# A change to a kernel

A Trainium2 kernel in Tile for eight cores. Each change is traced through the code before it is run; then its result is given, and at the end why.

## The inputs

From the reference program:

~~~python
kernel_name = 'mk_flamingo_gated_d2_seqx_r4_02be8a'
~~~

The reference program's inputs, by name, type and shape, before any split over the cores:

~~~text
x: bfloat16 [4, 512, 256]
ctx_1024: bfloat16 [4, 64, 256]
g_xattn: bfloat16 [2]
g_ffn: bfloat16 [2]
L0_xattn_Wq: bfloat16 [256, 256]
L0_xattn_Wk: bfloat16 [256, 256]
L0_xattn_Wv: bfloat16 [256, 256]
L0_xattn_Wo: bfloat16 [256, 256]
L0_ffn_gate_w: bfloat16 [8, 256]
L0_ffn_W1: bfloat16 [8, 256, 1024]
L0_ffn_b1: bfloat16 [8, 1024]
L0_ffn_W2: bfloat16 [8, 1024, 256]
L0_ffn_b2: bfloat16 [8, 256]
L0_ffn_sW1: bfloat16 [256, 1024]
L0_ffn_sb1: bfloat16 [1024]
L0_ffn_sW2: bfloat16 [1024, 256]
L0_ffn_sb2: bfloat16 [256]
L1_xattn_Wq: bfloat16 [256, 256]
L1_xattn_bq: bfloat16 [256]
L1_xattn_Wk: bfloat16 [256, 256]
L1_xattn_bk: bfloat16 [256]
L1_xattn_Wv: bfloat16 [256, 256]
L1_xattn_bv: bfloat16 [256]
L1_xattn_ln_gamma: bfloat16 [256]
L1_xattn_ln_beta: bfloat16 [256]
L1_ffn_Wr: bfloat16 [256, 8]
L1_ffn_W1: bfloat16 [8, 256, 1024]
L1_ffn_b1: bfloat16 [8, 1024]
L1_ffn_W2: bfloat16 [8, 1024, 256]
L1_ffn_b2: bfloat16 [8, 256]
~~~

## The kernel

This version passes the check below. Parts that the changes do not touch are left out, as marked.

~~~python
import concourse.bass as bass
import concourse.tile as tile
from concourse import mybir
from concourse.replica_groups import get_cc_xor_peer_info
F32 = mybir.dt.float32
BF = mybir.dt.bfloat16
U32 = mybir.dt.uint32
ALU = mybir.AluOpType
ACT = mybir.ActivationFunctionType
AX = mybir.AxisListType
I32 = mybir.dt.int32
PE, AC = mybir.EngineType.PE, mybir.EngineType.Activation
NE = 8
NB = 11
NS = 8
EPS = 1e-5
WARM0 = 16
def input_shard_spec():
    return {
        "x": (("core_a", "core_b"), "hbm", None),
        "ctx_1024": (("core_a", "core_b"), None, None),
    }
def kernel(tc, ins, outs):
# ... lines 24 to 26 left out
    with ExitStack() as st:
        cp = st.enter_context(tc.sbuf_pool(name="const", bufs=1))
        wk = st.enter_context(tc.sbuf_pool(name="work", bufs=2))
        hp = st.enter_context(tc.sbuf_pool(name="hid", bufs=3))
        ps = st.enter_context(tc.psum_pool(name="ps", bufs=1))
        def pst(shape, dt, tag, bufs):
            return ps.tile(shape, dt, name=tag, tag=tag, bufs=bufs)
        ones = cp.tile([128, 256], BF, name="ones")
        nc.vector.memset(ones[:], 1.0)
        def keep_warm(n):
            p = pst([128, 256], F32, "Y", 2)
            for _ in range(n):
                nc.tensor.matmul(p[:], lhsT=ones[:, 0:128], rhs=ones[:], start=True, stop=True)
        keep_warm(WARM0)
        ident = cp.tile([128, 128], BF, name="ident")
# ... lines 42 to 44 left out
        gt = cp.tile([128, 4], BF, name="gt")
        nc.gpsimd.dma_start(out=gt[:, 0:2], in_=ins["g_xattn"][None, :].to_broadcast([128, 2]))
        x_bf = cp.tile([128, 2, 256], BF, name="x_bf")
        ctx_sb = cp.tile([64, 256], BF, name="ctx_sb")
        def loadw(nm, eng):
            t = cp.tile([128, 2, 256], BF, name=nm, tag="wnat", bufs=4)
            eng.dma_start(out=t[:], in_=ins[nm].rearrange("(k p) d -> p k d", p=128))
            return t
# ... lines 53 to 58 left out
        sW = cp.tile([128, 8, 512], BF, name="sW", tag="t8")
# ... lines 60 to 64 left out
        rowsB = cp.tile([128, 128], BF, name="rowsB")
# ... lines 66 to 69 left out
        b1 = [cp.tile([8, 1024], BF, name=f"b1_{l}") for l in range(2)]
        b2 = [cp.tile([9, 256], BF, name=f"b2_{l}") for l in range(2)]
        wall = {}
        def loadall(l, u):
            wall[l, u] = t = cp.tile([128, 8, 2048], BF, name=f"wall_{l}_{u}")
            if u == 1:
                nc.sync.dma_start(out=t[:].rearrange("p e (k f) -> p (e k) f", k=2),
                                  in_=ins[f"L{l}_ffn_W1"].rearrange("e (k p) f -> p (e k) f", p=128))
            else:
                nc.sync.dma_start(out=t[:].rearrange("p e (c d) -> p (e c) d", c=8),
                                  in_=ins[f"L{l}_ffn_W2"].rearrange("e (c p) d -> p (e c) d", p=128))
# ... lines 81 to 89 left out
        bkb = cp.tile([64, 256], BF, name="bkb")
        nc.sync.dma_start(out=bkb[:], in_=ins["L1_xattn_bk"][None, :].to_broadcast([64, 256]))
        bvb = cp.tile([64, 256], BF, name="bvb")
        nc.sync.dma_start(out=bvb[:], in_=ins["L1_xattn_bv"][None, :].to_broadcast([64, 256]))
        gam = cp.tile([128, 256], BF, name="gam")
        nc.sync.dma_start(out=gam[:], in_=ins["L1_xattn_ln_gamma"][None, :].to_broadcast([128, 256]))
        bet = cp.tile([128, 256], BF, name="bet")
        nc.sync.dma_start(out=bet[:], in_=ins["L1_xattn_ln_beta"][None, :].to_broadcast([128, 256]))
        wr = cp.tile([128, 2, 8], BF, name="wr")
# ... lines 99 to 104 left out
        iota8 = cp.tile([128, 8], F32, name="iota8")
        nc.gpsimd.iota(iota8[:], pattern=[[1, 8]], base=0, channel_multiplier=0, allow_small_or_imprecise_dtypes=True)
        iotaP = cp.tile([128, 1], F32, name="iotaP")
        nc.gpsimd.iota(iotaP[:], pattern=[[0, 1]], base=0, channel_multiplier=1, allow_small_or_imprecise_dtypes=True)
        mhalf = cp.tile([128, 2], F32, name="mhalf")
        nc.gpsimd.memset(mhalf[:], -0.5)
        bm16 = cp.tile([128, 8, 16], F32, name="bm16")
        nc.gpsimd.memset(bm16[:], 1.0)
        nc.gpsimd.affine_select(out=bm16[:], in_=bm16[:], pattern=[[-16, 8], [0, 16]], compare_op=ALU.is_ge,
                                fill=0.0, base=0, channel_multiplier=1)
        nc.gpsimd.affine_select(out=bm16[:], in_=bm16[:], pattern=[[16, 8], [0, 16]], compare_op=ALU.is_ge,
                                fill=0.0, base=15, channel_multiplier=-1)
        iota128 = cp.tile([128, 128], BF, name="iota128")
        nc.gpsimd.iota(iota128[:], pattern=[[1, 128]], base=0, channel_multiplier=0, allow_small_or_imprecise_dtypes=True)
        iotaN = cp.tile([128, NB], F32, name="iotaN")
        nc.gpsimd.iota(iotaN[:], pattern=[[-128, NB]], base=2048, channel_multiplier=0, allow_small_or_imprecise_dtypes=True)
        iotaB = cp.tile([128, NB], F32, name="iotaB")
        nc.gpsimd.iota(iotaB[:], pattern=[[1, NB]], base=0, channel_multiplier=0, allow_small_or_imprecise_dtypes=True)
        upper = cp.tile([128, 128], BF, name="upper")
        nc.gpsimd.memset(upper[:], 1.0)
        nc.gpsimd.affine_select(out=upper[:], in_=upper[:], pattern=[[1, 128]], compare_op=ALU.is_gt,
                                fill=0.0, base=0, channel_multiplier=-1)
        DV = mybir.EngineType.DVE
        ordered = tc.manual_schedule(engines={PE, AC, DV})
        ordered.__enter__()
        warm = cp.tile([128, 1], F32, name="warm")
        nc.scalar.activation(warm[:], ones[:, 0:1], ACT.Gelu)
        tg = cp.tile([128, 4], F32, name="tg")
        tgh = cp.tile([128, 1], F32, name="tgh")
        def copy(eng, dst, src):
            (nc.vector.tensor_copy if eng == "v" else nc.scalar.copy)(dst, src)
        def transp(dst, src_list, eng, rows=128):
            n = len(src_list)
            p = pst([128, n, 128], BF, "tp", 2)
            for i, s in enumerate(src_list):
                nc.tensor.transpose(p[:, i, 0:rows], s, ident[0:rows, 0:rows])
            copy(eng, dst, p[:, :, 0:rows])
        def rstd(mv, nm):
            rs = cp.tile([128, 2], F32, name=f"rs_{nm}")
            ve = wk.tile([128, 2], F32, name="ve", tag="ve")
            nc.vector.tensor_scalar(ve[:], mv[:, :, 1], EPS, None, op0=ALU.add)
            nc.gpsimd.tensor_tensor(rs[:], ve[:], mhalf[:], op=ALU.pow)
            return rs
        def ln_stats(srcs, nm):
            mv = wk.tile([128, 2, 2], F32, name="mv", tag="mv")
            st6 = wk.tile([128, 2, 6], F32, name="bst", tag="bst")
            for i in range(2):
                nc.vector.bn_stats(st6[:, i, :], srcs[i])
            for i in range(2):
                nc.vector.bn_aggr(mv[:, i, :], st6[:, i, :])
            return mv, rstd(mv, nm)
        ctxT = cp.tile([128, 2, 64], BF, name="ctxT")
        transp(ctxT[:], [ctx_sb[:, 0:128], ctx_sb[:, 128:256]], "v", rows=64)
        def wT(w, e0, e1):
            t = cp.tile([128, 2, 256], BF, name="wT", tag="wT", bufs=3)
            for k in range(2):
                transp(t[:, k, :].rearrange("p (j o) -> p j o", j=2),
                       [w[:, j, 128 * k:128 * k + 128] for j in range(2)], e0 if k == 0 else e1)
            return t
        at16 = cp.tile([128, 8192], BF, name="at16", tag="t16")
        def proj(wt, tag):
            p = pst([128, 2, 64], F32, tag, 2)
            for j in range(2):
                for k in range(2):
                    nc.tensor.matmul(p[:, j, :], lhsT=wt[:, k, 128 * j:128 * j + 128], rhs=ctxT[:, k, :],
                                     start=(k == 0), stop=(k == 1))
            return p
        kbd, vbd = (at16[:, o:o + 1024].rearrange("p (j h s) -> p j h s", j=2, h=8) for o in (0, 1024))
        KW = at16[:, 2048:4096].rearrange("p (k j f) -> p k j f", k=2, j=2)
        VW = at16[:, 4096:6144].rearrange("p (q d) -> p q d", q=8)
        wk0T = wT(wk0, "v", "s")
        pk = proj(wk0T, "Y")
        mv, rs = ln_stats([x_bf[:, i, :] for i in range(2)], "a0")
# ... lines 178 to 182 left out
        vT = cp.tile([128, 2, 64], F32, name="vT")
# ... lines 184 to 187 left out
        xnk = cp.tile([128, 2, 256], BF, name="xn", tag="xn", bufs=2)
        xnT = cp.tile([128, 2, 256], BF, name="xnT", tag="xnT", bufs=2)
        for i in range(2):
            nc.vector.tensor_scalar(xnk[:, i, :], x_bf[:, i, :], mv[:, i, 0:1], rs[:, i:i + 1],
                                    op0=ALU.subtract, op1=ALU.mult)
        def make_KW(j):
            for k in range(2):
                p = pst([128, 512], F32, "A", 2)
                nc.tensor.matmul(p[:], lhsT=wq0[:, j, 128 * k:128 * k + 128], rhs=kbd[:, j].rearrange("p h s -> p (h s)"),
                                 start=True, stop=True)
                copy("v" if k == 0 else "s", KW[:, k, j, :], p[:])
# ... lines 199 to 204 left out
        vsum = cp.tile([128, 2], F32, name="vsum")
        nc.vector.tensor_reduce(vsum[:], vT[:], axis=AX.X, op=ALU.add)
        vsb = cp.tile([128, 2, 128], BF, name="vsb")
        nc.vector.tensor_copy(vsb[:], vsum[:, :, None].to_broadcast([128, 2, 128]))
        nc.vector.tensor_scalar(tgh[:], tg[:, 0:1], 0.5, None, op0=ALU.mult)
        sgT = cp.tile([128, 8, 256], BF, name="sgT", tag="h4")
        def scores(q):
            p = pst([128, 2, 256], F32, "A", 2)
            for u in range(2):
                pr = 2 * q + u
                j, hh = pr // 4, pr % 4
                for k in range(2):
                    nc.tensor.matmul(p[:, u, :], lhsT=KW[:, k, j, 128 * hh:128 * hh + 128], rhs=xnT[:, k, :],
                                     start=(k == 0), stop=(k == 1))
            nc.scalar.activation(sgT[:, 2 * q:2 * q + 2, :], p[:], ACT.Tanh, scale=0.125)
        def values(q):
            p = pst([128, 2, 256], F32, "Y", 2)
            for u in range(2):
                pr = 2 * q + u
                j, hh = pr // 4, pr % 4
                nc.tensor.matmul(p[:, u, :], lhsT=vbd[:, j].rearrange("p h s -> p (h s)")[:, 128 * hh:128 * hh + 128],
                                 rhs=wo0T[:, j, :], start=True, stop=True)
            nc.vector.tensor_scalar(VW[:, 2 * q:2 * q + 2, :], p[:], tgh[:], None, op0=ALU.mult)
        x1 = cp.tile([128, 2, 256], F32, name="x1", tag="xres", bufs=2)
        ao = [pst([128, 256], F32, "acc", 2) for i in range(2)]
        def attend(q):
            for pr in (2 * q, 2 * q + 1):
                for i in range(2):
                    nc.tensor.matmul(ao[i][:], lhsT=sgT[:, pr, 128 * i:128 * i + 128], rhs=VW[:, pr, :],
                                     start=(pr == 0), stop=(pr == 7))
# ... lines 235 to 246 left out
        xc = cp.tile([128, 2, 256], F32, name="xc", tag="xres", bufs=2)
# ... lines 248 to 250 left out
        bTs = cp.tile([128, 128], F32, name="bTs")
        gateT = cp.tile([128, 2, 8], BF, name="gateT")
        transp(bTs[:, None, :], [rowsB[:]], "s")
        nc.gpsimd.tensor_copy(gateT[:], bTs[:, 10:26].rearrange("p (k e) -> p k e", k=2))
        bqT = cp.tile([128, 2], BF, name="bqT")
# ... lines 256 to 259 left out
        keep_warm(8)
        def x_make0(i):
            nc.vector.tensor_tensor(x1[:, i, :], xc[:, i, :], ao[i][:], op=ALU.add)
        M1 = cp.tile([128, 2, 256], BF, name="M1")
        bqB = cp.tile([128, 256], F32, name="bqB")
        gamt = cp.tile([128, 256], F32, name="gamt")
        x1b = cp.tile([128, 2, 256], F32, name="x1b")
        def l1_context():
            wts = []
            for nm, w in (("wk1T", wk1), ("wv1T", wv1)):
                t = cp.tile([128, 2, 256], BF, name="wT", tag="wT", bufs=3)
                for k in range(2):
                    transp(t[:, k, :].rearrange("p (j o) -> p j o", j=2),
                           [w[:, j, 128 * k:128 * k + 128] for j in range(2)], "v")
                    yield
                wts.append(t)
            kv1 = []
            for nm, wt, bb in (("k1", wts[0], bkb), ("v1", wts[1], bvb)):
                p = pst([64, 256], F32, "tp", 2)
                for k in range(2):
                    nc.tensor.matmul(p[:], lhsT=ctxT[:, k, :], rhs=wt[:, k, :], start=(k == 0), stop=(k == 1))
                t = cp.tile([64, 256], BF, name=nm)
                nc.vector.tensor_tensor(t[:], p[:], bb[:], op=ALU.add)
                kv1.append(t)
                yield
            yield
            kvp = pst([128, 2, 128], F32, "tp", 2)
            for j in range(2):
                nc.tensor.matmul(kvp[:, j, :], lhsT=kv1[0][:, 128 * j:128 * j + 128], rhs=kv1[1][:, 128 * j:128 * j + 128],
                                 start=True, stop=True)
            kvbd = cp.tile([128, 2, 128], BF, name="kvbd")
            for j in range(2):
                nc.vector.scalar_tensor_tensor(kvbd[:, j, :], kvp[:, j, :], 0.25, bm16[:].rearrange("p a b -> p (a b)"),
                                               op0=ALU.mult, op1=ALU.mult)
            yield
            yield
            for k in range(2):
                mp = pst([128, 256], F32, "tp", 2)
                for j in range(2):
                    nc.tensor.matmul(mp[:, 128 * j:128 * j + 128], lhsT=wq1[:, j, 128 * k:128 * k + 128],
                                     rhs=kvbd[:, j, :], start=True, stop=True)
                nc.vector.tensor_copy(M1[:, k, :], mp[:])
                nc.vector.tensor_tensor(M1[:, k, 128 * k:128 * k + 128], mp[:, 128 * k:128 * k + 128], ident[:], op=ALU.add)
                yield
            yield
            cs = pst([128, 256], F32, "tp", 2)
            for k in range(2):
                nc.tensor.matmul(cs[:], lhsT=ones[:, 0:128], rhs=M1[:, k, :], start=(k == 0), stop=(k == 1))
            for k in range(2):
                nc.vector.scalar_tensor_tensor(M1[:, k, :], cs[:], -1.0 / 256, M1[:, k, :], op0=ALU.mult, op1=ALU.add)
            yield
            bqp = pst([128, 2, 128], F32, "tp", 2)
            for j in range(2):
                nc.tensor.matmul(bqp[:, j, :], lhsT=bqT[:, j:j + 1].to_broadcast([128, 128]), rhs=kvbd[:, j, :],
                                 start=True, stop=True)
            nc.vector.tensor_copy(bqB[:], bqp[:].rearrange("p a b -> p (a b)"))
            nc.gpsimd.tensor_scalar(gamt[:], gam[:], tg[:, 1:2], None, op0=ALU.mult)
            bett = cp.tile([128, 256], F32, name="bett")
            nc.gpsimd.tensor_scalar(bett[:], bet[:], tg[:, 1:2], None, op0=ALU.mult)
            for i in range(2):
                nc.gpsimd.tensor_tensor(x1b[:, i, :], x1[:, i, :], bett[:], op=ALU.add)
            yield
        hS = cp.tile([128, 8, 256], BF, name="hS", tag="h4")
        def moe(l, x_in, lag, x_make=None, extra=iter(())):
            xn = cp.tile([128, 2, 256], BF, name="xn", tag="xn", bufs=2)
            xT = cp.tile([128, 2, 256], BF, name="xnT", tag="xnT", bufs=2)
            mv = wk.tile([128, 2, 2], F32, name="mv", tag="mv")
            for i in range(2):
                if x_make is not None:
                    x_make(i)
                st6 = wk.tile([128, 6], F32, name="bst", tag="bst")
                nc.vector.bn_stats(st6[:], x_in[:, i, :])
                nc.vector.bn_aggr(mv[:, i, :], st6[:])
                nc.vector.tensor_scalar(xn[:, i, :], x_in[:, i, :], mv[:, i, 0:1], None, op0=ALU.subtract)
                transp(xT[:, :, 128 * i:128 * i + 128], [xn[:, i, 0:128], xn[:, i, 128:256]], "s")
            rs = rstd(mv, f"f{l}")
            rw = gateT if l == 0 else wr
            nb = 9 if l == 0 else 8
            def ct(shape, nm, dt=F32):
                return cp.tile(shape, dt, name=f"{nm}{l}")
            hAll = cp.tile([128, NS, 8, 128], BF, name="hAll", tag="t16")
            acc = [pst([128, 256], F32, "acc", 2) for i in range(2)]
            def adv(g, n=1):
                for _ in range(n):
                    next(g, None)
            def shared():
                xs = cp.tile([128, 2, 256], BF, name="xs", tag="xnT", bufs=2)
                for i in range(2):
                    dg = wk.tile([128, 128], BF, name="dg", tag="dg")
                    nc.scalar.activation(dg[:], ident[:], ACT.Copy, scale=rs[:, i:i + 1])
                    p = pst([128, 2, 128], F32, "Y", 2)
                    for k in range(2):
                        nc.tensor.matmul(p[:, k, :], lhsT=xn[:, i, 128 * k:128 * k + 128], rhs=dg[:], start=True, stop=True)
                    nc.scalar.copy(xs[:, :, 128 * i:128 * i + 128], p[:])
                yield
                for c2 in range(4):
                    p = pst([128, 2, 256], F32, "Y", 2)
                    for u in range(2):
                        c = 2 * c2 + u
                        for k in range(2):
                            nc.tensor.matmul(p[:, u, :], lhsT=sW1[:, k, 128 * c:128 * c + 128], rhs=xs[:, k, :],
                                             start=(k == 0), stop=(k == 1))
                    for u in range(2):
                        c = 2 * c2 + u
                        nc.scalar.activation(hS[:, c, :], p[:, u, :], ACT.Gelu, bias=bTs[:, c:c + 1])
                    yield
                for c in range(8):
                    for i in range(2):
                        nc.tensor.matmul(acc[i][:], lhsT=hS[:, c, 128 * i:128 * i + 128], rhs=sW2[:, c, :],
                                         start=(c == 0), stop=False)
                    yield
            gs = shared() if l == 0 else iter(())
            lp = pst([128, 2, 8], F32, "tp", 2)
            for i in range(2):
                for k in range(2):
                    nc.tensor.matmul(lp[:, i, :], lhsT=xT[:, k, 128 * i:128 * i + 128], rhs=rw[:, k, :],
                                     start=(k == 0), stop=(k == 1))
            keep_warm(4 if l == 0 else 6)
            mx = ct([128, 2, 8], "mx")
            mi = ct([128, 2, 8], "mi", U32)
            for i in range(2):
                nc.vector.max(mx[:, i, :], lp[:, i, :])
# ... lines 382 to 395 left out
            nc.gpsimd.tensor_tensor(dd[:], mx[:, :, 0:1], mx[:, :, 1:2], op=ALU.subtract)
            nc.gpsimd.tensor_tensor(dd[:, :, 0], dd[:, :, 0], rs[:], op=ALU.mult)
            th = ct([128, 2, 1], "th")
            nc.scalar.activation(th[:], dd[:], ACT.Tanh, scale=0.5)
            ww = ct([128, 2, 2], "ww")
            nc.gpsimd.tensor_scalar(ww[:, :, 0:1], th[:], 0.5, 0.5, op0=ALU.mult, op1=ALU.add)
            nc.gpsimd.tensor_scalar(ww[:, :, 1:2], th[:], -0.5, 0.5, op0=ALU.mult, op1=ALU.add)
            hi = ct([128, 8], "hi")
            nc.vector.tensor_scalar(hi[:], pp[:, 2, :], 128.5, None, op0=ALU.is_gt)
            nbe = ct([128, 8], "nbe")
            nc.vector.scalar_tensor_tensor(nbe[:], pp[:, 2, :], 0.5, hi[:], op0=ALU.is_gt, op1=ALU.add)
            bs9 = ct([128, 9], "bs9")
            nc.gpsimd.memset(bs9[:, 0:1], 0.0)
            nc.vector.tensor_tensor_scan(bs9[:, 1:9], nbe[:], nbe[:], 0.0, op0=ALU.add, op1=ALU.bypass)
            key = ct([128, 2, 8], "key")
            nc.vector.scalar_tensor_tensor(key[:], bs9[:, None, 0:8].to_broadcast([128, 2, 8]), 128.0, pp[:, 0:2, :],
                                           op0=ALU.mult, op1=ALU.add)
            ge = ct([128, NB, 7], "ge")
            nc.vector.tensor_tensor(ge[:], bs9[:, None, 1:8].to_broadcast([128, NB, 7]),
                                    iotaB[:, :, None].to_broadcast([128, NB, 7]), op=ALU.is_le)
            jk = ct([128, 2, 2, 8], "jk")
            nc.vector.tensor_tensor(jk[:], m[:], key[:, :, None, :].to_broadcast([128, 2, 2, 8]), op=ALU.mult)
            eidx = ct([128, NB + 1], "eidx", I32)
            with nc.allow_low_precision("small integer counts"):
                nc.vector.tensor_reduce(eidx[:, 0:NB], ge[:], axis=AX.X, op=ALU.add)
            kk = ct([128, 2, 2], "kk")
            nc.vector.tensor_reduce(kk[:], jk[:], axis=AX.X, op=ALU.add)
            nc.gpsimd.tensor_copy(eidx[:, NB:NB + 1], bs9[:, 8:9])
            oh = ct([8, NB], "oh", BF)
            nc.gpsimd.tensor_scalar(oh[:], eidx[0:8, 0:NB], iotaP[0:8, 0:1], None, op0=ALU.is_equal)
            d = ct([128, 2, 2, NB], "d", I32)
            nc.vector.tensor_tensor(d[:], iotaN[:, None, None, :].to_broadcast([128, 2, 2, NB]),
                                    kk[:, :, :, None].to_broadcast([128, 2, 2, NB]), op=ALU.add)
            nc.vector.tensor_scalar(d[:], d[:], 2047, None, op0=ALU.bitwise_and)
            col = ct([128, 2, NB], "col")
            nc.vector.tensor_tensor(col[:], d[:, :, 0, :], d[:, :, 1, :], op=ALU.min)
            wb = ct([128, 2, 2, NB], "wb")
            nc.gpsimd.tensor_scalar(wb[:], d[:], 127.5, None, op0=ALU.is_lt)
            nc.gpsimd.tensor_tensor(wb[:], wb[:], ww[:, :, :, None].to_broadcast([128, 2, 2, NB]), op=ALU.mult)
            cw = ct([128, 2, NB], "cw")
            nc.gpsimd.tensor_tensor(cw[:], wb[:, :, 0, :], wb[:, :, 1, :], op=ALU.add)
            comb = cp.tile([128, 2, 9], BF, name=f"comb{l}")
            nc.gpsimd.memset(comb[:], 1.0)
            mw = ct([128, 2, 2, 8], "mw")
            nc.gpsimd.tensor_tensor(mw[:], m[:], ww[:, :, :, None].to_broadcast([128, 2, 2, 8]), op=ALU.mult)
            nc.gpsimd.tensor_tensor(comb[:, :, 0:8], mw[:, :, 0, :], mw[:, :, 1, :], op=ALU.add)
            w1f = wall[l, 1][:].rearrange("p e f -> p (e f)")
            w2f = wall[l, 2][:].rearrange("p e f -> p (e f)")
            if l == 0:
                adv(gs, 2)
            else:
                keep_warm(8)
            def load_experts(lo, hi, eng):
                return nc.values_load_multi_w_load_instructions(
                    eidx[0:1, lo:hi], engines=[eng], min_val=0, max_val=7,
                    skip_runtime_bounds_check_because="it counts 7 comparisons, so it is in 0..7")[1]
            ev_pe = load_experts(0, NS, PE)
            nblk = nc.values_load_multi_w_load_instructions(
                eidx[0:1, NB:NB + 1], min_val=0, max_val=NB,
                skip_runtime_bounds_check_because="512 assignments fill at most 11 blocks")[1][0]
            cT = cp.tile([9, 2, 128], BF, name=f"cT{l}")
            def bias_rows():
                cTp = pst([9, 2, 128], BF, "tp", 2)
                for i in range(2):
                    nc.tensor.transpose(cTp[0:nb, i, :], comb[:, i, 0:nb], ident[:])
                nc.vector.tensor_copy(cT[0:nb], cTp[0:nb])
                yield
                for i in range(2):
                    nc.tensor.matmul(acc[i][:], lhsT=cT[0:nb, i, :], rhs=b2[l][0:nb, :], start=(l == 1), stop=False)
                yield
            gb = bias_rows()
            bb = ct([128, 8, NB], "bb")
            def w1_steps(b, epe, hb):
                S = wk.tile([128, 2, 128], BF, name="S", tag="S", bufs=3)
                for i in range(2):
                    nc.vector.tensor_scalar(S[:, i, :], iota128[:], col[:, i, b:b + 1], rs[:, i:i + 1],
                                            op0=ALU.is_equal, op1=ALU.mult)
                yield
                xg = pst([128, 2, 128], F32, "tp", 2)
                for h in range(2):
                    for i in range(2):
                        nc.tensor.matmul(xg[:, h, :], lhsT=xn[:, i, 128 * h:128 * h + 128], rhs=S[:, i, :],
                                         start=(i == 0), stop=(i == 1))
                xgT = wk.tile([128, 2, 128], BF, name="xgT", tag="xgT", bufs=3)
                nc.vector.tensor_copy(xgT[:], xg[:])
                yield
                for c4 in range(2):
                    p = pst([128, 4, 128], F32, "A", 2)
                    for u in range(4):
                        c = 4 * c4 + u
                        for k in range(2):
                            nc.tensor.matmul(p[:, u, :], lhsT=w1f[:, bass.ds(epe * 2048 + (1024 * k + 128 * c), 128)],
                                             rhs=xgT[:, k, :], start=(k == 0), stop=(k == 1))
                        if u == 3:
                            for c in range(4 * c4, 4 * c4 + 4):
                                nc.scalar.activation(hb[:, c, :], p[:, c - 4 * c4, :], ACT.Gelu, bias=bb[:, c, b:b + 1])
                        yield
            def w2_steps(b, epe, hb, stop):
                Sw = wk.tile([128, 2, 128], BF, name="Sw", tag="Sw", bufs=2)
                for i in range(2):
                    nc.vector.tensor_scalar(Sw[:, i, :], iota128[:], col[:, i, b:b + 1], cw[:, i, b:b + 1],
                                            op0=ALU.is_equal, op1=ALU.mult)
                yield
                y = pst([128, 256], F32, "Y", 2)
                for c in range(8):
                    nc.tensor.matmul(y[:], lhsT=hb[:, c, :], rhs=w2f[:, bass.ds(epe * 2048 + 256 * c, 256)],
                                     start=(c == 0), stop=(c == 7))
                    if c == 2:
                        STp = pst([128, 2, 128], BF, "tp", 2)
                        for i in range(2):
                            nc.tensor.transpose(STp[:, i, :], Sw[:, i, :], ident[:])
                        ST = wk.tile([128, 2, 128], BF, name="ST", tag="ST", bufs=2)
                        nc.vector.tensor_copy(ST[:], STp[:])
                    yield
                ysb = wk.tile([128, 256], BF, name="ysb", tag="ysb", bufs=2)
                nc.vector.tensor_copy(ysb[:], y[:])
                yield
                for i in range(2):
                    nc.tensor.matmul(acc[i][:], lhsT=ST[:, i, :], rhs=ysb[:], start=False, stop=stop)
                yield
            g1 = [w1_steps(b, ev_pe[b], hAll[:, b]) for b in range(NS)]
            g2 = [w2_steps(b, ev_pe[b], hAll[:, b], b == NS - 1) for b in range(NS)]
            adv(g1[0], 2)
            bbp = pst([128, 8, NB], F32, "tp", 2)
            for c in range(8):
                nc.tensor.matmul(bbp[:, c, :], lhsT=b1[l][:, 128 * c:128 * c + 128], rhs=oh[:], start=True, stop=True)
            nc.scalar.copy(bb[:], bbp[:])
            adv(g1[1])
            for t in range(NS + lag + 1):
                b2i = t - lag
                if b2i == 0:
                    adv(g2[0])
                for c in range(8):
                    if t < NS:
                        adv(g1[t])
                        adv(gs)
                    if c == 3 and t + 1 < NS:
                        adv(g1[t + 1])
                    if 0 <= b2i < NS:
                        adv(g2[b2i])
                    if c == 5 and t + 2 < NS:
                        adv(g1[t + 2])
                    if c == 5 and 0 <= b2i + 1 < NS and b2i >= 0:
                        adv(g2[b2i + 1])
                    if c == 4 and 0 <= b2i - 1 < NS:
                        adv(g2[b2i - 1])
                    if b2i >= 1 and c % 2 == 1:
                        adv(extra)
                if 0 <= b2i < NS:
                    adv(g2[b2i])
                if t < 2:
                    adv(gb)
            adv(extra, 100)
            with tc.If(nblk > NS):
                e_pe = load_experts(NS, NB, PE)
                for b in range(NS, NB):
                    for _ in w1_steps(b, e_pe[b - NS], hAll[:, b - NS]):
                        pass
                    for _ in w2_steps(b, e_pe[b - NS], hAll[:, b - NS], b == NB - 1):
                        pass
            return acc
        acc = moe(0, x1, lag=4, x_make=x_make0, extra=l1_context())
        every = cp.tile([128, 8, 512], BF, name="every", tag="t8")
        nc.gpsimd.memset(every[:], 0.0)
        x2h = cp.tile([128, 2, 256], BF, name="x2h", tag="xn", bufs=2)
        x2t = cp.tile([128, 2, 256], F32, name="x2t")
        x2b = cp.tile([128, 2, 256], F32, name="x2b", tag="xres", bufs=2)
        xT1 = cp.tile([128, 2, 256], BF, name="xnT", tag="xnT", bufs=2)
        pa = pst([128, 2, 256], F32, "A", 2)
        chain = tc.manual_schedule(engines={mybir.EngineType.Pool})
        chain.__enter__()
        for i in range(2):
            nc.vector.scalar_tensor_tensor(x2h[:, i, :], acc[i][:], tg[:, 2:3], x1[:, i, :], op0=ALU.mult, op1=ALU.add)
        for i in range(2):
            transp(xT1[:, :, 128 * i:128 * i + 128], [x2h[:, i, 0:128], x2h[:, i, 128:256]], "s")
        for i in range(2):
            for k in range(2):
                nc.tensor.matmul(pa[:, i, :], lhsT=xT1[:, k, 128 * i:128 * i + 128], rhs=M1[:, k, :],
                                 start=(k == 0), stop=(k == 1))
        keep_warm(30)
        mv, rs1 = ln_stats([x2h[:, i, :] for i in range(2)], "a1")
        for i in range(2):
            nc.scalar.activation(x2t[:, i, :], acc[i][:], ACT.Copy, scale=tg[:, 2:3])
            nc.gpsimd.tensor_tensor(x2b[:, i, :], x2t[:, i, :], x1b[:, i, :], op=ALU.add)
        w = [wk.tile([128, 256], F32, name="w", tag="w") for i in range(2)]
        for i in range(2):
            nc.vector.scalar_tensor_tensor(w[i][:], pa[:, i, :], rs1[:, i:i + 1], bqB[:], op0=ALU.mult, op1=ALU.add)
        mv, rs2 = ln_stats([w[i][:] for i in range(2)], "b1")
        x3 = cp.tile([128, 2, 256], F32, name="x3", tag="xres", bufs=2)
        for i in range(2):
            nc.vector.scalar_tensor_tensor(w[i][:], w[i][:], mv[:, i, 0:1], gamt[:], op0=ALU.subtract, op1=ALU.mult)
        def x_make1(i):
            nc.vector.scalar_tensor_tensor(x3[:, i, :], w[i][:], rs2[:, i:i + 1], x2b[:, i, :], op0=ALU.mult, op1=ALU.add)
        chain.__exit__(None, None, None)
        acc = moe(1, x3, lag=2, x_make=x_make1)
        mine = cp.tile([128, 2, 256], BF, name="mine", tag="xnT", bufs=2)
# ... lines 592 to 606 left out
        ov = out.rearrange("b (h i p) d -> p (b h) i d", h=2, p=128)
        nc.sync.dma_start(out=ov[:, 0], in_=mine[:])
        for q, (lo, hi) in enumerate(((1, 3), (3, 5), (5, 8))):
# ... lines 610 to 612 left out
~~~

## The check

Each version is built for the chip and then run in the instruction-level simulator with its race detector on. The run must end, and the outputs must be finite and agree with the reference within bounds. A version can fail by a data race, a semaphore race, a deadlock, NaN or inf, wrong values, a read of memory that it has not written, or a refusal by the build. The simulator fills memory that was never written with NaN and refuses most reads of bytes that still belong to an earlier tile. Tile gives a tile its slot at its first write; tiles of one tag take their slots in the order in which the code first writes them, while other ready work may be reordered; a deadlock over slots is found when the kernel is built.

## Change 1, to the kernel above

~~~diff
--- before.py
+++ after.py
@@ -11,8 +11,8 @@
 I32 = mybir.dt.int32
 PE, AC = mybir.EngineType.PE, mybir.EngineType.Activation
 NE = 8
-NB = 11
-NS = 8
+RING = 4
+MINC = 40
 EPS = 1e-5
 WARM0 = 16
 def input_shard_spec():
@@ -114,12 +114,10 @@
                                 fill=0.0, base=0, channel_multiplier=1)
         nc.gpsimd.affine_select(out=bm16[:], in_=bm16[:], pattern=[[16, 8], [0, 16]], compare_op=ALU.is_ge,
                                 fill=0.0, base=15, channel_multiplier=-1)
-        iota128 = cp.tile([128, 128], BF, name="iota128")
-        nc.gpsimd.iota(iota128[:], pattern=[[1, 128]], base=0, channel_multiplier=0, allow_small_or_imprecise_dtypes=True)
-        iotaN = cp.tile([128, NB], F32, name="iotaN")
-        nc.gpsimd.iota(iotaN[:], pattern=[[-128, NB]], base=2048, channel_multiplier=0, allow_small_or_imprecise_dtypes=True)
-        iotaB = cp.tile([128, NB], F32, name="iotaB")
-        nc.gpsimd.iota(iotaB[:], pattern=[[1, NB]], base=0, channel_multiplier=0, allow_small_or_imprecise_dtypes=True)
+        iota1 = cp.tile([128, 256], BF, name="iota1")
+        nc.gpsimd.iota(iota1[:], pattern=[[1, 256]], base=1, channel_multiplier=0, allow_small_or_imprecise_dtypes=True)
+        iota512 = cp.tile([128, 512], F32, name="iota512")
+        nc.gpsimd.iota(iota512[:], pattern=[[1, 512]], base=0, channel_multiplier=0, allow_small_or_imprecise_dtypes=True)
         upper = cp.tile([128, 128], BF, name="upper")
         nc.gpsimd.memset(upper[:], 1.0)
         nc.gpsimd.affine_select(out=upper[:], in_=upper[:], pattern=[[1, 128]], compare_op=ALU.is_gt,
@@ -337,7 +335,7 @@
             nb = 9 if l == 0 else 8
             def ct(shape, nm, dt=F32):
                 return cp.tile(shape, dt, name=f"{nm}{l}")
-            hAll = cp.tile([128, NS, 8, 128], BF, name="hAll", tag="t16")
+            hAll = cp.tile([128, RING, 8, 256], BF, name="hAll", tag="t16")
             acc = [pst([128, 256], F32, "acc", 2) for i in range(2)]
             def adv(g, n=1):
                 for _ in range(n):
@@ -369,6 +367,11 @@
                                          start=(c == 0), stop=False)
                     yield
             gs = shared() if l == 0 else iter(())
+            bb = ct([128, 8, 8], "bb")
+            bbp = pst([128, 8, 8], F32, "Y", 2)
+            for c in range(8):
+                nc.tensor.matmul(bbp[:, c, :], lhsT=b1[l][:, 128 * c:128 * c + 128], rhs=ident[0:8, 0:8], start=True, stop=True)
+            nc.scalar.copy(bb[:], bbp[:])
             lp = pst([128, 2, 8], F32, "tp", 2)
             for i in range(2):
                 for k in range(2):
@@ -400,40 +403,15 @@
             ww = ct([128, 2, 2], "ww")
             nc.gpsimd.tensor_scalar(ww[:, :, 0:1], th[:], 0.5, 0.5, op0=ALU.mult, op1=ALU.add)
             nc.gpsimd.tensor_scalar(ww[:, :, 1:2], th[:], -0.5, 0.5, op0=ALU.mult, op1=ALU.add)
-            hi = ct([128, 8], "hi")
-            nc.vector.tensor_scalar(hi[:], pp[:, 2, :], 128.5, None, op0=ALU.is_gt)
-            nbe = ct([128, 8], "nbe")
-            nc.vector.scalar_tensor_tensor(nbe[:], pp[:, 2, :], 0.5, hi[:], op0=ALU.is_gt, op1=ALU.add)
-            bs9 = ct([128, 9], "bs9")
-            nc.gpsimd.memset(bs9[:, 0:1], 0.0)
-            nc.vector.tensor_tensor_scan(bs9[:, 1:9], nbe[:], nbe[:], 0.0, op0=ALU.add, op1=ALU.bypass)
-            key = ct([128, 2, 8], "key")
-            nc.vector.scalar_tensor_tensor(key[:], bs9[:, None, 0:8].to_broadcast([128, 2, 8]), 128.0, pp[:, 0:2, :],
-                                           op0=ALU.mult, op1=ALU.add)
-            ge = ct([128, NB, 7], "ge")
-            nc.vector.tensor_tensor(ge[:], bs9[:, None, 1:8].to_broadcast([128, NB, 7]),
-                                    iotaB[:, :, None].to_broadcast([128, NB, 7]), op=ALU.is_le)
-            jk = ct([128, 2, 2, 8], "jk")
-            nc.vector.tensor_tensor(jk[:], m[:], key[:, :, None, :].to_broadcast([128, 2, 2, 8]), op=ALU.mult)
-            eidx = ct([128, NB + 1], "eidx", I32)
-            with nc.allow_low_precision("small integer counts"):
-                nc.vector.tensor_reduce(eidx[:, 0:NB], ge[:], axis=AX.X, op=ALU.add)
-            kk = ct([128, 2, 2], "kk")
-            nc.vector.tensor_reduce(kk[:], jk[:], axis=AX.X, op=ALU.add)
-            nc.gpsimd.tensor_copy(eidx[:, NB:NB + 1], bs9[:, 8:9])
-            oh = ct([8, NB], "oh", BF)
-            nc.gpsimd.tensor_scalar(oh[:], eidx[0:8, 0:NB], iotaP[0:8, 0:1], None, op0=ALU.is_equal)
-            d = ct([128, 2, 2, NB], "d", I32)
-            nc.vector.tensor_tensor(d[:], iotaN[:, None, None, :].to_broadcast([128, 2, 2, NB]),
-                                    kk[:, :, :, None].to_broadcast([128, 2, 2, NB]), op=ALU.add)
-            nc.vector.tensor_scalar(d[:], d[:], 2047, None, op0=ALU.bitwise_and)
-            col = ct([128, 2, NB], "col")
-            nc.vector.tensor_tensor(col[:], d[:, :, 0, :], d[:, :, 1, :], op=ALU.min)
-            wb = ct([128, 2, 2, NB], "wb")
-            nc.gpsimd.tensor_scalar(wb[:], d[:], 127.5, None, op0=ALU.is_lt)
-            nc.gpsimd.tensor_tensor(wb[:], wb[:], ww[:, :, :, None].to_broadcast([128, 2, 2, NB]), op=ALU.mult)
-            cw = ct([128, 2, NB], "cw")
-            nc.gpsimd.tensor_tensor(cw[:], wb[:, :, 0, :], wb[:, :, 1, :], op=ALU.add)
+            pos1 = ct([128, 2, 8], "pos1")
+            nc.vector.scalar_tensor_tensor(pos1[:], pp[:, 0:2, :], 1.0, msum[:], op0=ALU.add, op1=ALU.mult)
+            cnt = ct([128, 8], "cnt")
+            cols = ct([128, 8], "cols", I32)
+            nc.vector.tensor_scalar(cols[:], pp[:, 2, :], float(MINC), None, op0=ALU.max)
+            nc.vector.tensor_copy(cnt[:], pp[:, 2, :])
+            off9 = ct([128, 9], "off9")
+            nc.gpsimd.memset(off9[:, 0:1], 0.0)
+            offi = ct([128, 8], "offi", I32)
             comb = cp.tile([128, 2, 9], BF, name=f"comb{l}")
             nc.gpsimd.memset(comb[:], 1.0)
             mw = ct([128, 2, 2, 8], "mw")
@@ -445,14 +423,30 @@
                 adv(gs, 2)
             else:
                 keep_warm(8)
-            def load_experts(lo, hi, eng):
+            def load(src, engines, lo, hi):
                 return nc.values_load_multi_w_load_instructions(
-                    eidx[0:1, lo:hi], engines=[eng], min_val=0, max_val=7,
-                    skip_runtime_bounds_check_because="it counts 7 comparisons, so it is in 0..7")[1]
-            ev_pe = load_experts(0, NS, PE)
-            nblk = nc.values_load_multi_w_load_instructions(
-                eidx[0:1, NB:NB + 1], min_val=0, max_val=NB,
-                skip_runtime_bounds_check_because="512 assignments fill at most 11 blocks")[1][0]
+                    src, engines=engines, min_val=lo, max_val=hi,
+                    skip_runtime_bounds_check_because="counts and running counts of at most 256 and 512 choices")[1]
+            def one_hot(e, marked=True):
+                S = wk.tile([128, 2, 256], BF, name="S", tag="S", bufs=3)
+                for i in range(2):
+                    o, a = S[:, i, :], iota1[:]
+                    if marked:
+                        o, a = o.shape_from_register(dv1[e]), a.shape_from_register(dv1[e])
+                    nc.vector.tensor_scalar(o, a, pos1[:, i, e:e + 1], rs[:, i:i + 1], op0=ALU.is_equal, op1=ALU.mult)
+                return S
+            pe1 = [nc.tensor.shape_register(e) for e in range(8)]
+            ac1 = [nc.scalar.shape_register(e) for e in range(8)]
+            dv1 = [nc.vector.shape_register(e) for e in range(8)]
+            dv2 = [nc.vector.shape_register(8 + e) for e in range(8)]
+            S0 = one_hot(0, marked=False)
+            nv = load(cols[0:1, 0:8], [PE, AC, DV], MINC, 256)
+            for e in (0, 4):
+                r4 = range(e, e + 4)
+                nc.tensor.move_shape(pe1[e:e + 4], [[(1, nv[x])] for x in r4])
+                nc.scalar.move_shape(ac1[e:e + 4], [[(1, nv[x])] for x in r4])
+                nc.vector.move_shape(dv2[e:e + 4], [[(1, nv[x]), (256, 2)] for x in r4])
+                nc.vector.move_shape(dv1[e:e + 4], [[(1, nv[x])] for x in r4])
             cT = cp.tile([9, 2, 128], BF, name=f"cT{l}")
             def bias_rows():
                 cTp = pst([9, 2, 128], BF, "tp", 2)
@@ -464,95 +458,108 @@
                     nc.tensor.matmul(acc[i][:], lhsT=cT[0:nb, i, :], rhs=b2[l][0:nb, :], start=(l == 1), stop=False)
                 yield
             gb = bias_rows()
-            bb = ct([128, 8, NB], "bb")
-            def w1_steps(b, epe, hb):
-                S = wk.tile([128, 2, 128], BF, name="S", tag="S", bufs=3)
+            yc = cp.tile([128, 2, 768], BF, name=f"yc{l}", tag="yc")
+            ST = cp.tile([128, 4, 256], BF, name=f"ST{l}", tag="ST")
+            ov = []
+            def scatter_weights():
+                nc.vector.tensor_tensor_scan(off9[:, 1:9], cnt[:], cnt[:], 0.0, op0=ALU.add, op1=ALU.bypass)
+                nc.vector.tensor_copy(offi[:], off9[:, 0:8])
+                key = ct([128, 2, 8], "key")
+                nc.vector.tensor_tensor(key[:], pos1[:], off9[:, None, 0:8].to_broadcast([128, 2, 8]), op=ALU.add)
+                jk = ct([128, 2, 2, 8], "jk")
+                nc.vector.tensor_tensor(jk[:], m[:], key[:, :, None, :].to_broadcast([128, 2, 2, 8]), op=ALU.mult)
+                kk = ct([128, 2, 2], "kk")
+                nc.vector.tensor_reduce(kk[:], jk[:], axis=AX.X, op=ALU.add)
+                nc.vector.tensor_scalar(kk[:], kk[:], -1.0, None, op0=ALU.add)
+                ov.extend(load(offi[0:1, 0:8], [DV], 0, 512))
+                yield
+                Sw = cp.tile([128, 2, 512], BF, name=f"Sw{l}", tag="Sw")
                 for i in range(2):
-                    nc.vector.tensor_scalar(S[:, i, :], iota128[:], col[:, i, b:b + 1], rs[:, i:i + 1],
-                                            op0=ALU.is_equal, op1=ALU.mult)
-                yield
-                xg = pst([128, 2, 128], F32, "tp", 2)
+                    t = [wk.tile([128, 512], BF, name="swt", tag="swt", bufs=2) for _ in range(2)]
+                    for k in range(2):
+                        nc.vector.tensor_scalar(t[k][:], iota512[:], kk[:, i, k:k + 1], ww[:, i, k:k + 1],
+                                                op0=ALU.is_equal, op1=ALU.mult)
+                        yield
+                    nc.vector.tensor_tensor(Sw[:, i, :], t[0][:], t[1][:], op=ALU.add)
+                    yield
+                for j in range(4):
+                    STp = pst([128, 2, 128], BF, "tp", 2)
+                    for i in range(2):
+                        nc.tensor.transpose(STp[:, i, :], Sw[:, i, 128 * j:128 * j + 128], ident[:])
+                    nc.vector.tensor_copy(ST[:, j, :], STp[:].rearrange("p i t -> p (i t)"))
+                    yield
+            gw = scatter_weights()
+            def w1_steps(e):
+                hb = hAll[:, e % RING]
+                S = S0 if e == 0 else one_hot(e)
+                yield
+                xg = pst([128, 2, 256], F32, "tp", 2)
                 for h in range(2):
                     for i in range(2):
-                        nc.tensor.matmul(xg[:, h, :], lhsT=xn[:, i, 128 * h:128 * h + 128], rhs=S[:, i, :],
-                                         start=(i == 0), stop=(i == 1))
-                xgT = wk.tile([128, 2, 128], BF, name="xgT", tag="xgT", bufs=3)
-                nc.vector.tensor_copy(xgT[:], xg[:])
-                yield
-                for c4 in range(2):
-                    p = pst([128, 4, 128], F32, "A", 2)
-                    for u in range(4):
-                        c = 4 * c4 + u
+                        nc.tensor.matmul(xg[:, h, :].shape_from_register(pe1[e]), lhsT=xn[:, i, 128 * h:128 * h + 128],
+                                         rhs=S[:, i, :].shape_from_register(pe1[e]), start=(i == 0), stop=(i == 1))
+                xgT = wk.tile([128, 2, 256], BF, name="xgT", tag="xgT", bufs=2)
+                nc.vector.tensor_copy(xgT[:].shape_from_register(dv2[e]), xg[:].shape_from_register(dv2[e]))
+                yield
+                for c2 in range(4):
+                    p = pst([128, 2, 256], F32, "A", 2)
+                    for u in range(2):
+                        c = 2 * c2 + u
                         for k in range(2):
-                            nc.tensor.matmul(p[:, u, :], lhsT=w1f[:, bass.ds(epe * 2048 + (1024 * k + 128 * c), 128)],
-                                             rhs=xgT[:, k, :], start=(k == 0), stop=(k == 1))
-                        if u == 3:
-                            for c in range(4 * c4, 4 * c4 + 4):
-                                nc.scalar.activation(hb[:, c, :], p[:, c - 4 * c4, :], ACT.Gelu, bias=bb[:, c, b:b + 1])
-                        yield
-            def w2_steps(b, epe, hb, stop):
-                Sw = wk.tile([128, 2, 128], BF, name="Sw", tag="Sw", bufs=2)
-                for i in range(2):
-                    nc.vector.tensor_scalar(Sw[:, i, :], iota128[:], col[:, i, b:b + 1], cw[:, i, b:b + 1],
-                                            op0=ALU.is_equal, op1=ALU.mult)
-                yield
-                y = pst([128, 256], F32, "Y", 2)
-                for c in range(8):
-                    nc.tensor.matmul(y[:], lhsT=hb[:, c, :], rhs=w2f[:, bass.ds(epe * 2048 + 256 * c, 256)],
-                                     start=(c == 0), stop=(c == 7))
-                    if c == 2:
-                        STp = pst([128, 2, 128], BF, "tp", 2)
-                        for i in range(2):
-                            nc.tensor.transpose(STp[:, i, :], Sw[:, i, :], ident[:])
-                        ST = wk.tile([128, 2, 128], BF, name="ST", tag="ST", bufs=2)
-                        nc.vector.tensor_copy(ST[:], STp[:])
+                            nc.tensor.matmul(p[:, u, :].shape_from_register(pe1[e]),
+                                             lhsT=w1f[:, 2048 * e + 1024 * k + 128 * c:2048 * e + 1024 * k + 128 * c + 128],
+                                             rhs=xgT[:, k, :].shape_from_register(pe1[e]), start=(k == 0), stop=(k == 1))
+                    for u in range(2):
+                        c = 2 * c2 + u
+                        nc.scalar.activation(hb[:, c, :].shape_from_register(ac1[e]), p[:, u, :].shape_from_register(ac1[e]),
+                                             ACT.Gelu, bias=bb[:, c, e:e + 1])
                     yield
-                ysb = wk.tile([128, 256], BF, name="ysb", tag="ysb", bufs=2)
-                nc.vector.tensor_copy(ysb[:], y[:])
-                yield
-                for i in range(2):
-                    nc.tensor.matmul(acc[i][:], lhsT=ST[:, i, :], rhs=ysb[:], start=False, stop=stop)
-                yield
-            g1 = [w1_steps(b, ev_pe[b], hAll[:, b]) for b in range(NS)]
-            g2 = [w2_steps(b, ev_pe[b], hAll[:, b], b == NS - 1) for b in range(NS)]
+            def w2_steps(e):
+                hb = hAll[:, e % RING]
+                y = pst([128, 2, 256], F32, "Y", 2)
+                for h in range(2):
+                    for c in range(8):
+                        o = 2048 * e + 256 * c + 128 * h
+                        nc.tensor.matmul(y[:, h, :].shape_from_register(pe1[e]), lhsT=w2f[:, o:o + 128],
+                                         rhs=hb[:, c, :].shape_from_register(pe1[e]), start=(c == 0), stop=(c == 7))
+                        if c % 2:
+                            yield
+                nc.vector.tensor_copy(yc[:, :, bass.ds(ov[e], 256)], y[:])
+                yield
+            g1 = [w1_steps(e) for e in range(8)]
+            g2 = [w2_steps(e) for e in range(8)]
             adv(g1[0], 2)
-            bbp = pst([128, 8, NB], F32, "tp", 2)
-            for c in range(8):
-                nc.tensor.matmul(bbp[:, c, :], lhsT=b1[l][:, 128 * c:128 * c + 128], rhs=oh[:], start=True, stop=True)
-            nc.scalar.copy(bb[:], bbp[:])
             adv(g1[1])
-            for t in range(NS + lag + 1):
+            for t in range(8 + lag):
                 b2i = t - lag
-                if b2i == 0:
-                    adv(g2[0])
-                for c in range(8):
-                    if t < NS:
+                for q in range(4):
+                    if t < 8:
                         adv(g1[t])
                         adv(gs)
-                    if c == 3 and t + 1 < NS:
+                    if q == 1 and t + 1 < 8:
                         adv(g1[t + 1])
-                    if 0 <= b2i < NS:
-                        adv(g2[b2i])
-                    if c == 5 and t + 2 < NS:
+                    if 0 <= b2i < 8:
+                        adv(g2[b2i], 2)
+                    if q == 2 and t + 2 < 8:
                         adv(g1[t + 2])
-                    if c == 5 and 0 <= b2i + 1 < NS and b2i >= 0:
-                        adv(g2[b2i + 1])
-                    if c == 4 and 0 <= b2i - 1 < NS:
-                        adv(g2[b2i - 1])
-                    if b2i >= 1 and c % 2 == 1:
+                    if t >= 1:
+                        adv(gw)
+                    if b2i >= 1:
                         adv(extra)
-                if 0 <= b2i < NS:
+                if 0 <= b2i < 8:
                     adv(g2[b2i])
                 if t < 2:
                     adv(gb)
+                adv(gs, 2)
             adv(extra, 100)
-            with tc.If(nblk > NS):
-                e_pe = load_experts(NS, NB, PE)
-                for b in range(NS, NB):
-                    for _ in w1_steps(b, e_pe[b - NS], hAll[:, b - NS]):
-                        pass
-                    for _ in w2_steps(b, e_pe[b - NS], hAll[:, b - NS], b == NB - 1):
-                        pass
+            for j in range(4):
+                yt = pst([128, 256], BF, "tp", 2)
+                for h in range(2):
+                    nc.tensor.transpose(yt[:, 128 * h:128 * h + 128], yc[:, h, 128 * j:128 * j + 128], ident[:])
+                ysb = wk.tile([128, 256], BF, name="ysb", tag="ysb", bufs=2)
+                copy("v" if j % 2 == 0 else "s", ysb[:], yt[:])
+                for i in range(2):
+                    nc.tensor.matmul(acc[i][:], lhsT=ST[:, j, 128 * i:128 * i + 128], rhs=ysb[:], start=False, stop=(j == 3))
             return acc
         acc = moe(0, x1, lag=4, x_make=x_make0, extra=l1_context())
         every = cp.tile([128, 8, 512], BF, name="every", tag="t8")
~~~

### Trace

1. The hunks, in order.
 - Constants: `NB`, `NS` give way to `RING = 4`, `MINC = 40`.
 - Iotas: `iota128`, `iotaN`, `iotaB` are removed; `iota1` (256 bf16, base 1) and `iota512` (512 fp32) are added.
 - `hAll` becomes `[128, RING, 8, 256]`, tag "t16".
 - `bb`, `bbp` move up; `bbp` uses PSUM tag "Y" and multiplies `b1` by `ident[0:8, 0:8]`.
 - Block bookkeeping is replaced by `pos1`, `cols`, `cnt`, `off9`, `offi`.
 - Register loads and shape registers `pe1`, `ac1`, `dv1`, `dv2`; helper `one_hot`.
 - `yc`, `ST`, `Sw`, `swt` and generator `scatter_weights`; `w1_steps`, `w2_steps` per expert with register widths.
 - A new loop with four quarters per trip; `tc.If` is removed; a final transpose and accumulation over `yc` is added.

2. Space. `hAll` was 8·8·128·2 = 16384 bytes per partition and is now 4·8·256·2 = 16384. Additions are `yc` 3072, `ST` 2048, `Sw` 2048, `swt` 2048, `iota512` 2048, and 1536 more for `S`. The printed parts do not give the whole total, since many declarations are left out. PSUM tags stay "A", "Y", "tp", "acc", two slots each: eight banks. `y` is 2·256·4 = 2048 bytes, exactly one bank.

3. Moved bias. `bbp[:, c, :]` is `b1` columns as stationary, `[8,128]`, times an 8×8 identity: `[128, 8]`, expert on the column. `bb[:, c, e:e + 1]` then is expert e's bias. Its eight writes cover all 64 columns that `nc.scalar.copy(bb[:], bbp[:])` reads. This use closes.

4. Widths and `S`. `cols` is max(count, 40), loaded as `nv`. `pos1` is one plus the position where `msum` selects an expert, assuming the unseen `pp` counts earlier choices. `iota1` starts at 1, so unchosen tokens with 0 never match. Columns from count to `nv` become zero in `S`. Does any read of `S` exceed the write? `S0` writes 256; the others write `dv1[e]`, and the matmul reads `pe1[e]`, both loaded with `nv[e]`. That width agrees.

5. `xg`, `xgT`, `p`, `hb`. Each `xg` half is written for `nv[e]` columns. The copy uses `dv2[e]`, `[(1, nv[x]), (256, 2)]`, so it reads only the two written runs. The `A` matmuls read `nv[e]` columns of `xgT`, and Gelu reads `nv[e]` columns of `p`. No tail is touched on this path.

6. `scatter_weights`. It yields after `ov.extend`, after each of two one-hot products and their sum for both i (six), and after four transposes: 11 yields. `adv(gw)` runs four times per trip from t=1, so it finishes in t=3. In layer 1, lag 2, the first use of `ov[0]` is at the end of t=2, and `ov` was filled at t=1. `kk` is the running offset plus zero-based position, in 0..511; `Sw` has 512 columns, and all four `ST[:, j, :]` are written before the final loop.

7. `yc` bounds and coverage. The last offset is at most 512, so `bass.ds(ov[e], 256)` ends at most at 768, the declared width. Expert e's full 256-column write is overwritten from `ov[e+1]` by the next one, in order on the vector engine. The offsets sum true counts, so the final columns 0..511 hold only valid results, if the copies can run.

8. Can those copies run? In `w2_steps`, the writes are `nc.tensor.matmul(y[:, h, :].shape_from_register(pe1[e]), ...)`: columns 0..`nv[e]`−1 of each half. The read is `nc.vector.tensor_copy(yc[:, :, bass.ds(ov[e], 256)], y[:])`: all 256 columns of both halves. For a count of 64, 64 columns per half are written and 192 are read unwritten. Could all counts be 256? There are 256 tokens and two choices each, 512 in total over eight experts; at most two can have 256, so at least six experts leave a tail.

9. Does any line fill the tail? No memset of `y` exists. `first_mm` clears bits rather than data: the Trainium skill's page on PSUM says bytes of the region the matmul does not write keep their old data. In layer 0 the "Y" slots previously held the `shared()` tiles `[128, 2, 256]`, so the tail holds an earlier tile's bytes. The simulator refuses exactly this read. The harmlessness shown in step 7 concerns values only and does not close it. The first such copy ends `w2_steps(0)` at t=4 of layer 0 (or a later expert if expert 0 has 256 tokens).

10. Ring of four against lag 4. `hb = hAll[:, e % RING]`; experts 0 and 4 share slot 0. `g1[4]` is advanced at t=2, q=2 (one-hot) and t=3, q=1 (`xg`). At t=4, q=0, `adv(g1[t])` writes chunks 0 and 1 of slot 0 for expert 4; only afterwards does `adv(g2[b2i], 2)` issue expert 0's reads of chunks 0..3. At q=1, chunks 2 and 3 are written and chunks 4..7 are read. At q=2, h=1 starts over with chunks 0..3, already expert 4's. Tile keeps the code's order for these dependences, so expert 0's second product uses expert 4's activations for much of its sum. Experts 1 to 3 meet the same at t=5..7. Layer 1, with lag 2, is free of it: slot 0 is read at t=2 and rewritten at t=4.

11. Slots and hangs. `shared()` has 13 yields: two before the loop, then six per trip, finishing in t=1, before any `y` opens at t=4. In layer 1 `gs` is empty. Every "tp" tile is consumed before its generator yields, so two slots suffice. `S` has three slots and at most about three live tiles; `S` and `xgT` first writes follow the code. No slot cycle appears.

12. The tail. `yt` is `[128, 256]` bf16, transposed from bf16 `yc`, both halves written before the copy; `ST` as stationary gives tokens on partitions. `stop=(j == 3)` closes each `acc`. Shapes and dtypes agree.

13. Weighing. Two faults stand. The four-slot ring overwritten at lag 4 would give finite wrong values, found only on comparing outputs. The full-width `y[:]` read past `nv[e]` columns is met during layer 0, on every schedule and for nearly every expert, and stops the run first. The forecast is a refused read of PSUM bytes that still hold another tile's data, with wrong values as the alternative if that read were let through.

Verdict before the run: it reads memory that it has not written, or goes out of bounds (chance of passing: 4 in 100).

### Result

The version was refused by the build.

~~~text
ValueError: Not enough space for pool "work" with 10.75 kb per partition, max_allocated=0 in MemoryType.SB. There was 1.96875 kb per partition left
Pool allocated at kernel.py:34
~~~

## Trying a fix

Pool "work" needs 10.75 KB per partition and 1.96875 remain, 8.78125 too few. Its tags sum to that: `S` 3, `xgT` 2, `swt` 2, `w` 2, `ysb` 1, `dg` 0.5, small ones 0.25. In const, `yc` 3, `ST` 2, `Sw` 2 and `iota512` 2 set it off. A repair can merge tiles whose lives do not meet: `yc` after `hS` saves 3, `Sw` in the idle `xres` slot 2, `x2t` between the two `ST` 2, `swt` with `w` 2, and two `S` buffers 1: 10 KB. Moving `every` could disturb left-out lines. Steps 8 and 10 show what this refusal hid: the unwritten tail of `y`, cured by a memset, and slot 0 overwritten at lag 4, cured by lag 3.

~~~diff
--- before.py
+++ after.py
@@ -429,5 +429,5 @@
                     skip_runtime_bounds_check_because="counts and running counts of at most 256 and 512 choices")[1]
             def one_hot(e, marked=True):
-                S = wk.tile([128, 2, 256], BF, name="S", tag="S", bufs=3)
+                S = wk.tile([128, 2, 256], BF, name="S", tag="S", bufs=2)
                 for i in range(2):
                     o, a = S[:, i, :], iota1[:]
@@ -459,5 +459,5 @@
                 yield
             gb = bias_rows()
-            yc = cp.tile([128, 2, 768], BF, name=f"yc{l}", tag="yc")
+            yc = cp.tile([128, 2, 768], BF, name=f"yc{l}", tag="h4")
             ST = cp.tile([128, 4, 256], BF, name=f"ST{l}", tag="ST")
             ov = []
@@ -474,7 +474,7 @@
                 ov.extend(load(offi[0:1, 0:8], [DV], 0, 512))
                 yield
-                Sw = cp.tile([128, 2, 512], BF, name=f"Sw{l}", tag="Sw")
+                Sw = cp.tile([128, 2, 512], BF, name=f"Sw{l}", tag="xres", bufs=2)
                 for i in range(2):
-                    t = [wk.tile([128, 512], BF, name="swt", tag="swt", bufs=2) for _ in range(2)]
+                    t = [wk.tile([128, 512], BF, name="swt", tag="w") for _ in range(2)]
                     for k in range(2):
                         nc.vector.tensor_scalar(t[k][:], iota512[:], kk[:, i, k:k + 1], ww[:, i, k:k + 1],
@@ -518,4 +518,5 @@
                 hb = hAll[:, e % RING]
                 y = pst([128, 2, 256], F32, "Y", 2)
+                nc.vector.memset(y[:], 0.0)
                 for h in range(2):
                     for c in range(8):
@@ -562,9 +563,9 @@
                     nc.tensor.matmul(acc[i][:], lhsT=ST[:, j, 128 * i:128 * i + 128], rhs=ysb[:], start=False, stop=(j == 3))
             return acc
-        acc = moe(0, x1, lag=4, x_make=x_make0, extra=l1_context())
+        acc = moe(0, x1, lag=3, x_make=x_make0, extra=l1_context())
         every = cp.tile([128, 8, 512], BF, name="every", tag="t8")
         nc.gpsimd.memset(every[:], 0.0)
         x2h = cp.tile([128, 2, 256], BF, name="x2h", tag="xn", bufs=2)
-        x2t = cp.tile([128, 2, 256], F32, name="x2t")
+        x2t = cp.tile([128, 2, 256], F32, name="x2t", tag="ST")
         x2b = cp.tile([128, 2, 256], F32, name="x2b", tag="xres", bufs=2)
         xT1 = cp.tile([128, 2, 256], BF, name="xnT", tag="xnT", bufs=2)
~~~

The merges free 10 KB against 8.78125, leaving about 1.2. Each merged tile is first written after its predecessor's last use in the code, so no slot cycle should arise; left-out users of `xres` or `h4` are the risk. The memset covers all of `y`, and the starting matmuls overwrite their columns. At lag 3, expert 0's reads end before expert 4 writes. Still unproved are the register-shaped accesses. Chance of passing: 66 in 100.

The patched version passed the check.

The pass confirms that the merged tiles fit, without a slot deadlock, and the patch cures the fault for the check; the patched version was not run on a chip. The merges relied on left-out lines not using `xres` or `h4` in conflict. The memset of `y` and `lag=3` were never tested alone. The patch gives up a third `S` buffer and one trip of lag. Copying only `nv[e]` columns could replace the memset.

## Why change 1 failed

The SBUF pools share one partition, and "work" must fit in what "const", opened first, leaves; the message compares the two. By the message's figures the original kernel left only 416 bytes after "const" and "work". The change adds 7360 bytes net to "const" and, through the wider `S` and `xgT`, also takes "work" from 8960 to 11008. Within one pool, and without `offset=`, separate tags reserve separate space even when their tiles' lives never meet.

On a chip. The build refuses this version, so no program exists and nothing reaches a chip.

The trace in hindsight. Step 2 stopped too early. "The printed parts do not give the whole total" is true, but a lower bound was enough. It listed 12800 bytes of additions without setting the removed tiles against them, left out `iota1` and the growth of `xgT`, and never added `wall` (four tiles of 32768 bytes). The "const" tiles that are printed come to 210560 bytes with 32-byte rounding. With 11008 for "work" this exceeds 212992, the roughly 208 KiB that the Trainium skill's SBUF page calls usable, before any unseen tile counts.

Steps 8 and 9 then followed the full-width read `y[:]`, and step 13 ranked it first although a build refusal precedes any run. That read stands in the printed code, but no run reached it unpatched. The patched version fills `y` before its matmuls.

Step 10's reuse of `hAll` at `lag=4` also holds by the code's order, and was not run either. With `lag=3` expert 0's reads end in trip 3 and expert 4's writes begin in trip 4.

The patch can drop one `S` buffer, because each `xg` reads its `S` before the one-hot after next is written.

To carry over. When a change adds or widens pool tiles in a kernel with large resident weights, add up the printed tiles as a lower bound, per tag times buffers, and compare that with the partition's usable bytes before tracing any run-time fault.
